# A change to a kernel

A Trainium2 kernel in raw Bass. Each change is traced through the code before it is run; then its result is given, and at the end why.

## The inputs

The reference program's inputs, by name, type and shape:

~~~text
L0_attn_x: float32 [16, 256, 128]
L0_attn_h_filter: float32 [4, 128]
L0_attn_g_filter: float32 [4, 128]
L0_attn_h_synth: float32 [4, 128]
L0_attn_g_synth: float32 [4, 128]
L0_attn_norm_gamma: float32 [128]
L0_attn_norm_beta: float32 [128]
L0_ffn_ln1_w: float32 [4, 128]
L0_ffn_ln2_w: float32 [4, 128]
L0_ffn_wq: float32 [4, 128, 1024]
L0_ffn_wk: float32 [4, 128, 256]
L0_ffn_wv: float32 [4, 128, 256]
L0_ffn_wo: float32 [4, 1024, 128]
L0_ffn_wr: float32 [4, 128, 8]
L0_ffn_wg: float32 [4, 8, 128, 256]
L0_ffn_wu: float32 [4, 8, 128, 256]
L0_ffn_wd: float32 [4, 8, 256, 128]
L0_c: float32 [16, 128]
L0_wmod: float32 [128, 768]
~~~

## The kernel

This version passes the check below. Parts that the changes do not touch are left out, as marked.

~~~python
from contextlib import ExitStack
import numpy as np
import concourse.bass as bass
from concourse import mybir
F32 = mybir.dt.float32
F32R = mybir.dt.float32r
BF16 = mybir.dt.bfloat16
U32 = mybir.dt.uint32
ALU = mybir.AluOpType
ACT = mybir.ActivationFunctionType
AX = mybir.AxisListType.X
P = 128
B, S, C = 16, 256, 128
NT = B * S // P
ST = S // P
L, NH, NKV, HD, FF, NE = 4, 16, 4, 64, 256, 8
TAPS = 4
LH = 8
EPS = 1e-5
ATTN_EPS = 1e-6
NEG = -8.0e9
# ... lines 22 to 28 stand in the diff
    ang = (pos[:, None] * inv).astype(np.float32)
    emb = np.concatenate([ang, ang], axis=-1)
    cos, sin = np.cos(emb).astype(np.float32), np.sin(emb).astype(np.float32)
    sin[:, :HD // 2] *= -1.0
# ... lines 33 to 47 stand in the diff
    def take(self, *shape):
        n = int(np.prod(shape))
        ap = self.t[:, self.at:self.at + n]
        self.at += n
        assert self.at <= self.size, self.at
        if len(shape) == 2:
            ap = ap.rearrange("p (a b) -> p a b", a=shape[0])
        if len(shape) == 3:
            ap = ap.rearrange("p (a b c) -> p a b c", a=shape[0], b=shape[1])
        return ap
def bass_program(nc, I, out):
    ctx = ExitStack()
    with ctx:
        ARENA_AT, SIZE = 20480, 52200
        arena = Arena(nc.alloc_sbuf_tensor_at("arena", [P, SIZE], F32, offset=ARENA_AT), SIZE)
        def take_f32r(name, *shape):
            n = int(np.prod(shape))
            arena.at += -arena.at % 8
            t = nc.alloc_sbuf_tensor_at(name, [P, n], F32R, offset=ARENA_AT + 4 * arena.at)
            arena.take(n)
            return Arena(t, n).take(*shape)
        sel_exp = ctx.enter_context(nc.sbuf_tensor("sel_exp", [3 * NE, NE * P], BF16))
        comb_parts = ctx.enter_context(nc.sbuf_tensor("comb_parts", [P, 4, 3 * NE], BF16))
        combT = ctx.enter_context(nc.sbuf_tensor("combT", [3 * NE, PAIR], BF16))
        ident_bf = ctx.enter_context(nc.sbuf_tensor("ident_bf", [P, P], BF16))
        psum = ctx.enter_context(nc.psum_tensor("psum", [P, 8, 512], F32))
        sems = {}
        def sem(name):
            if name not in sems:
                sems[name] = ctx.enter_context(nc.semaphore(name))
            return sems[name]
# ... lines 79 to 81 left out
        consts = arena.take(K_END)
        ident = consts[:, K_ID:K_ID + P]
# ... lines 84 to 96 stand in the diff
        done_flags = arena.take(16)
        arena.at += -arena.at % 8
# ... lines 99 to 104 left out
        arena.at = before_moe_w
# ... lines 106 to 111 left out
        rows = arena.take(5, C)
# ... lines 113 to 134 left out
        arena.at = at_q
        xc_a = arena.take(NT, C)
        arena.at = at_q
        syn = arena.take(B, S)
        arena.at = at_q
        sq2 = arena.take(NT, C)
        sq = x
        arena.at = shared
        hT = arena.take(S)
        after_hT = arena.at
        xs = arena.take(ST, C)
        z = arena.take(ST, C)
# ... lines 147 to 159 stand in the diff
        negmax = arena.take(4, 8)
        rowsum = arena.take(4, 8)
# ... lines 162 to 173 stand in the diff
        junk2 = arena.take(4, C)
        ms2 = arena.take(4)
# ... lines 176 to 191 left out
        RING = 4
# ... lines 193 to 199 left out
        arena.at = SIZE - 3 * NE * FF - 8
        assert arena.at >= max(experts_end, attention_end)
        w_hi = [take_f32r(f"w{m}_hi", NE * FF) for m in range(3)]
        arena.at = before_moe_w
# ... lines 204 to 215 left out
        def _(sp):
            def load(dst, src, name):
                sp.dma_start(dst, src).then_inc(sem(name), 16)
# ... lines 219 to 224 left out
            for q, n in enumerate(["h_filter", "g_filter", "h_synth", "g_synth"]):
                load(filt[:, q, :], I[n + "_T"], "filt_in")
            for q, n in enumerate(["L0_attn_norm_gamma", "L0_attn_norm_beta"]):
                load(gamma_beta[0:B, q, :], I[n].rearrange("(a c) -> a c", a=1).partition_broadcast(B), "rows_in")
            load(sel_seq[0:B].rearrange("p b m -> p (b m)"), I["sel_seq"], "rows_in")
            load(lnw[:, 0, :], I["ln1_T"], "small_in")
# ... lines 231 to 240 stand in the diff
                sp.dma_start(wu, I["L0_ffn_wu"][d].rearrange("l e h f -> (l h) e f")).then_inc(sem("wmoe_in"), 16)
                wdv = I["L0_ffn_wd"][d].rearrange("l e (f p) n -> (l p) e f n", p=P)
                for f in range(2):
                    sp.dma_start(wd[:, :, f, :], wdv[:, :, f, :]).then_inc(sem("wmoe_in"), 16)
                sp.dma_start(wr, I["L0_ffn_wr"][d].rearrange("l h n -> (l h) n")).then_inc(sem("wmoe_in"), 16)
# ... lines 246 to 248 left out
            with sp.Fori(0, L - 1) as l:
                phase_done(sp, 1 + 2 * l)
                attn_weights(l + 1)
                phase_done(sp, 2 + 2 * l)
                moe_weights(l + 1)
            ov = out.rearrange("b (t p) c -> p (b t) c", p=P)
            for q in range(4):
# ... lines 256 to 299 stand in the diff
        def all_pairs(eng, l, experts):
            experts(l * NP_, 0, 0, True, False)
# ... lines 302 to 306 left out
        def _(pe):
            T = nc.tensor
# ... lines 309 to 314 left out
            for b in range(B):
# ... lines 316 to 320 left out
                for t in range(ST):
                    mm = T.transpose(psum[:, b % 2, t * P:(t + 1) * P], xc_a[:, b * ST + t, :], ident)
# ... lines 323 to 343 left out
            for g in range(8):
                mm = T.transpose(psum[:, 4 + g // 4, (g % 4) * P:(g % 4 + 1) * P],
# ... lines 346 to 348 left out
            for b in range(B):
                r = slice(64 * (b % 2), 64 * (b % 2) + 64)
                bank = [6, 7][b // 8] if b % 2 == 0 else [0, 1][b // 8]
                mm = T.matmul(psum[:, bank, (b // 2 % 4) * P:(b // 2 % 4 + 1) * P], q_tok[r, b // 2, :], v_tok[r, b // 2, :],
# ... lines 353 to 358 left out
            for b in range(B):
                mm = T.matmul(psum[:, 4 + b // 8, (b % 8) * 64:(b % 8 + 1) * 64], zmat[:, b, :], qf[:, b, :],
                              start=True, stop=True)
            mm.then_inc(sem("numden_mm"), 1)
            for b in range(B):
                pe.wait_ge(sem("syn_ready"), 1)
                if b >= 4:
                    pe.wait_ge(sem("yt_copied"), b - 3)
                bank = [0, 1, 6, 7][b % 4]
# ... lines 368 to 389 stand in the diff
                    bank_is_free(i + 1)
# ... lines 391 to 403 stand in the diff
                    mm.then_inc(sem("t_full"), 1)
                weigh(q, 0, n)
                weigh(q, 2, n).then_inc(sem("o_full"), 1)
            def weigh(q, i, n):
                pe.wait_ge(sem("t_free"), 1 + n + i + 2)
                c0 = 128 * i
                def head(h, tile):
# ... lines 411 to 419 stand in the diff
                head(0, 1)
                return head(1, 1)
            def turn_h(sg, n, k, started):
                pe.wait_ge(sem("z_ready"), 1 + sg + 1)
                if started:
                    pe.wait_ge(sem("t_free"), 1 + t_waited(n, k))
# ... lines 426 to 449 stand in the diff
                for t in range(ST):
# ... lines 451 to 474 stand in the diff
                for t in range(ST):
                    for c in range(NH // 2):
# ... lines 477 to 490 stand in the diff
                if not first:
# ... lines 492 to 505 stand in the diff
                        prepare(l * NP_, q - 2, False, sg)
                        attend(4 * sg + q, q, n + T_LAST[q], T_LAST[q])
                    k = s_place(S_END, True)
                    project_out(sg, k, s_waited(sg, k))
            PREP_AT_PE = {2: 0, 4: 1, 8: 2, 10: 3, 11: 4, 12: 5, 13: 6, 14: 7, 15: 8}
            OWN_AT_PE = {0: 9, 1: 10}
            def prepare(pg, step, running=True, last_sg=None):
                if step == 0:
                    pe.wait_ge(sem("z2_ready"), 1 + pg + 1)
                    if not running:
                        pe.wait_ge(sem("s_free"), 1 + s_index(last_sg, s_place(S_HEAD[3] + 3, True)) + 1)
                    pe.wait_ge(sem("comb_bc_ready"), 1 + NE * pg - (1 if running else 0))
                    for t in range(4):
                        mm = T.transpose(psum[:, prep_bank(running, 0), t * P:(t + 1) * P], z2[:, t, :], ident)
                    mm.then_inc(sem("h2T_mm"), 1)
                if step == 1:
                    pe.wait_ge(sem("h2T_ready"), pg + 1)
                    pe.wait_ge(sem("comb_bc_ready"), 1 + NE * pg)
                    for t in range(4):
                        mm = T.matmul(psum[:, prep_bank(running, 1), t * NE:(t + 1) * NE], h2T[:, t * P:(t + 1) * P], wr,
                                      start=True, stop=True)
                    mm.then_inc(sem("logits_mm"), 1)
                if step == 2:
                    pe.wait_ge(sem("comb_ready"), pg + 1)
                    for t in range(4):
                        mm = T.transpose(psum[0:3 * NE, 6, t * 64:(t + 1) * 64].bitcast(BF16), comb_parts[:, t, :],
# ... lines 532 to 584 left out
            with pe.Fori(0, L) as l:
# ... lines 586 to 598 stand in the diff
                    prepare(l * NP_, step, False)
# ... lines 600 to 602 left out
        def _(act):
            A = nc.scalar
            act.wait_ge(sem("pool_const"), 2)
            for name in ACT_FROM_ONE:
                A.copy(done_flags[:, 0:1], done_flags[:, 5:6]).then_inc(sem(name), 1)
                act.wait_ge(sem(name), 1)
            act.wait_ge(sem("c_in"), 16)
            A.activation(scT, cT, ACT.Silu).then_inc(sem("silu_c"), 1)
# ... lines 611 to 640 left out
            def exps(qg, q):
                act.wait_ge(sem("negmax_ready"), qg + 1)
                for k in range(8):
                    i, t = k // 2, k % 2
                    a = probs[:, q, i, 0:P] if t == 0 else probs[:, q, i, P:3 * P]
                    ins = A.activation(a, a, ACT.Exp, bias=negmax[:, q, k:k + 1], accum_out=rowsum[:, q, k:k + 1])
                ins.then_inc(sem("exp_done"), 1)
            def copy_probs(q, n, k):
                for i in range(4):
                    act.wait_ge(sem("t_full"), n + i + 1)
                    A.copy(probsT[:, 4 * (q % 2) + i, :], psum[:, t_bank(k + i), 0:3 * P]).then_inc(sem("t_free"), 1)
            def copy_h(n, k):
# ... lines 653 to 672 stand in the diff
                    c = bass.ds(s * W_PIECE, W_PIECE)
                    A.copy(w_hi[m][:, c], w_all[m][:, c]).then_inc(sem("w_hi_ready"), 1)
            def sequence(l, s, first, last):
                sg = l * B + s
                n = t_index(sg, 0)
                new = T_LAST if last else T_NEW
                if not first:
                    copy_probs(2, n + T_OLD[2], T_OLD[2])
                exps(4 * sg, 0)
                if not first:
                    copy_probs(3, n + T_OLD[3], T_OLD[3])
                exps(4 * sg + 1, 1)
# ... lines 685 to 696 stand in the diff
                    prepare(l * NP_, 0, 0, False)
                    for q in (2, 3):
                        copy_probs(q, n + T_LAST[q], T_LAST[q])
                    prepare(l * NP_, 1, 0, False)
            PREP_AT_ACT = {3: 0, 5: 1, 11: 3, 12: 4, 13: 5, 14: 6, 15: 7}
            OWN_AT_ACT = {0: 8, 1: 9, 2: 10}
            def prepare(pg, step, par, running=True):
                if step == 0:
                    act.wait_ge(sem("h2T_mm"), pg + 1)
                    A.mul(h2_hi[:, par, :], psum[:, prep_bank(running, 0), :], lnw_now[:, 1:2])
                    A.mul(h2T, psum[:, prep_bank(running, 0), :], lnw_now[:, 1:2]).then_inc(sem("h2T_ready"), 1)
# ... lines 708 to 742 left out
            with act.Fori(0, L) as l:
# ... lines 744 to 755 stand in the diff
                for step in range(3, 8):
                    prepare(l * NP_, step, 0)
                all_pairs(act, l, experts)
                A.copy(done_flags[:, 0:1], done_flags[:, 5:6]).then_inc(sem("phase_end"), 1)
        @block.gpsimd
        def _(pool):
            G = nc.gpsimd
            G.dma_start(sel_exp[:, :], I["sel_exp"]).then_inc(sem("sel_exp_in"), 16)
            G.memset(minus_half, -0.5).then_inc(sem("pool_const"), 1)
            G.memset(done_flags[:, 5:8], 0.0).then_inc(sem("pool_const"), 1)
# ... lines 766 to 769 left out
            for a, n in ((hp, S), (low1, S // 2), (high1, S // 2), (low2, S // 4), (high2, S // 4)):
                G.memset(a[:, :, 0:1], 0.0)
                ins = G.memset(a[:, :, n + 1:a.shape[-1]], 0.0)
# ... lines 773 to 779 left out
            G.memset(done_flags[:, 1:2], 0.0).then_inc(sem("phase_end"), 1)
            def load_x(sg, s):
                pool.wait_ge(sem("z_ready"), 1 + sg)
                G.tensor_tensor(done_flags[:, 6:7], done_flags[:, 7:8], done_flags[:, 7:8], ALU.add)
                G.tensor_copy(xs, x[:, bass.ds(s * ST, ST), :]).then_inc(sem("xs_ready"), 1)
            def root(sg):
                pool.wait_ge(sem("ms_ready"), sg + 1)
                G.tensor_tensor(rstd, ms, minus_half[:, 0:ST], ALU.pow).then_inc(sem("rstd_ready"), 1)
            def normalise(qg, q):
                pool.wait_ge(sem("rinv_ready"), qg + 1)
                r = rinv[:, q, :].rearrange("p (i t) -> p i t", t=2)
                for t in range(2):
# ... lines 792 to 807 stand in the diff
                if not first:
                    normalise(4 * sg - 1, 3)
                if not last:
                    root(sg + 1)
                normalise(4 * sg, 0)
                if last:
                    prepare(l * NP_, 0, 0)
# ... lines 815 to 821 stand in the diff
            def prepare(pg, p, step):
                if step == 0:
                    pool.wait_ge(sem("z2_ready"), 1 + pg)
                    G.tensor_tensor(done_flags[:, 6:7], done_flags[:, 7:8], done_flags[:, 7:8], ALU.add)
                    G.tensor_copy(xs2, x[:, bass.ds(p * 4, 4), :]).then_inc(sem("xs2_ready"), 1)
                if step == 1:
                    pool.wait_ge(sem("ms2_ready"), pg + 1)
                    G.tensor_tensor(rstd2, ms2, minus_half[:, 0:4], ALU.pow).then_inc(sem("rstd2_ready"), 1)
# ... lines 830 to 840 left out
            with pool.Fori(0, L) as l:
                phase_done(pool, 2 * l)
                pool.wait_ge(sem("small_in"), 32)
                for j in range(2):
                    ins = G.tensor_copy(lnw_now[:, j:j + 1], lnw[:, j, bass.ds(l, 1)])
# ... lines 846 to 855 stand in the diff
                G.memset(done_flags[:, 1:2], 0.0).then_inc(sem("phase_end"), 1)
        @block.vector
        def _(dve):
            V = nc.vector
            class Steps:
                def __init__(self, base):
                    self.base, self.n = base, 0
                def __call__(self, ins):
                    ins.then_inc(sem("dve_step"), 1)
# ... lines 865 to 1011 left out
            def mean_square(sg):
                dve.wait_ge(sem("xs_ready"), sg + 1)
                for t in range(ST):
                    ins = V.tensor_tensor_reduce(junk[:, t, :], xs[:, t, :], xs[:, t, :], 1.0 / C, EPS, ALU.mult, ALU.add,
                                                 ms[:, t:t + 1])
                ins.then_inc(sem("ms_ready"), 1)
            def scale_rows(sg):
                dve.wait_ge(sem("rstd_ready"), sg + 1)
                for t in range(ST):
# ... lines 1021 to 1056 stand in the diff
            def copy_v(n):
                dve.wait_ge(sem("s_full"), n + 1)
                V.tensor_copy(v.rearrange("p t c -> p (t c)"), psum[:, s_bank(S_V), :]).then_inc(sem("s_free"), 1)
            def mask_and_max(sg, q, first, last):
                for i in range(4):
                    k = s_place(S_HEAD[q] + i, last)
                    n = s_index(sg, k, first)
                    dve.wait_ge(sem("s_full"), n + 1)
# ... lines 1065 to 1069 left out
                                           rowmax[:, q, 2 * i + 1:2 * i + 2]).then_inc(sem("s_free"), 1)
                dve.wait_ge(sem("s_free"), 1 + n + 1)
                V.tensor_scalar(negmax[:, q, :], rowmax[:, q, :], -1.0, None, ALU.mult) \
                    .then_inc(sem("negmax_ready"), 1)
            def invert(qg, q):
                dve.wait_ge(sem("exp_done"), qg + 1)
                V.reciprocal(rinv[:, q, :], rowsum[:, q, :]).then_inc(sem("rinv_ready"), 1)
            def copy_o(qg, q):
                dve.wait_ge(sem("o_full"), qg + 1)
                V.tensor_copy(oT[:, 2 * q:2 * q + 2, :].rearrange("p a b -> p (a b)"), psum[:, O_BANK, :]) \
                    .then_inc(sem("o_free"), 1)
            def update_x(sg, s, k, n):
                dve.wait_ge(sem("s_full"), n + 1)
                xv = x[:, bass.ds(s * ST, ST), :]
                V.tensor_tensor(xv, xv, psum[:, s_bank(k), 0:S].rearrange("p (t c) -> p t c", t=ST), ALU.add) \
# ... lines 1085 to 1095 stand in the diff
                    c = bass.ds(s * W_PIECE, W_PIECE)
                    V.tensor_tensor(w_lo[m][:, c], w_all[m][:, c], w_hi[m][:, c].bitcast(F32), ALU.subtract) \
                        .then_inc(sem("w_lo_ready"), 1)
            def sequence(l, s, first, last):
                sg = l * B + s
                mask_and_max(sg, 0, first, last)
                if not first:
                    invert(4 * sg - 1, 3)
                    copy_o(4 * sg - 2, 2)
                if not last:
                    mean_square(sg + 1)
                mask_and_max(sg, 1, first, last)
                invert(4 * sg, 0)
                if not last:
                    scale_rows(sg + 1)
                if not first:
                    copy_o(4 * sg - 1, 3)
                copy_v(s_index(sg, S_V, first))
                invert(4 * sg + 1, 1)
                if not first:
                    update_x(sg - 1, s - 1, S_OUT, s_index(sg, S_OUT))
                if not last:
                    low_h_rows(sg + 1, t_index(sg, T_H))
                else:
                    prepare(l * NP_, 0, 0)
                mask_and_max(sg, 2, first, last)
# ... lines 1122 to 1133 stand in the diff
                    invert(4 * sg + 3, 3)
                    copy_o(4 * sg + 2, 2)
                    prepare(l * NP_, 5, 0)
                    prepare(l * NP_, 2, 0, False)
                    copy_o(4 * sg + 3, 3)
                    k = s_place(S_END, True)
                    update_x(sg, s, k, s_index(sg, k))
                    prepare(l * NP_, 3, 0)
            PREP_STEPS = 15
            def prepare(pg, part, par, running=True):
                st = Steps(STEPS0 + pg * PREP_STEPS)
                if part == 0:
                    dve.wait_ge(sem("xs2_ready"), pg + 1)
                    for t in range(4):
                        ins = V.tensor_tensor_reduce(junk2[:, t, :], xs2[:, t, :], xs2[:, t, :], 1.0 / C, EPS,
# ... lines 1149 to 1151 left out
                if part == 1:
                    dve.wait_ge(sem("rstd2_ready"), pg + 1)
                    for t in range(4):
                        ins = V.tensor_scalar(z2[:, t, :], xs2[:, t, :], rstd2[:, t:t + 1], None, ALU.mult)
# ... lines 1156 to 1227 left out
            with dve.Fori(0, L) as l:
                phase_done(dve, 2 * l)
# ... lines 1230 to 1242 stand in the diff
                prepare(l * NP_, 4, 0)
                all_pairs(dve, l, experts)
# ... lines 1245 to 1247 left out
            for q in range(4):
                xq = seqs(x)[:, q * NQ:(q + 1) * NQ]
                gq = gb_rows[:, q * NQ:(q + 1) * NQ, :].rearrange("p b (a c) -> p b a c", a=1)
                V.tensor_tensor(xq, xq, gq.broadcast_to([P, NQ, ST, C]), ALU.mult).then_inc(sem("out_gated"), 1)
                dve.wait_ge(sem("out_gated"), q + 1)
                V.tensor_tensor(seqs(x1)[:, q * NQ:(q + 1) * NQ], seqs(x1)[:, q * NQ:(q + 1) * NQ], xq, ALU.add) \
                    .then_inc(sem("out_ready"), 1)
def kernel(**inputs):
    import concourse.bacc as _bacc
# ... lines 1257 to 1270 stand in the diff
        a = np.ascontiguousarray(a)
        arrays["in_" + n] = a
        aps[n] = nc.dram_tensor("in_" + n, a.shape, mybir.dt.from_np(a.dtype), kind="ExternalInput").ap()
    out = nc.dram_tensor("out_0", (B, S, C), F32, kind="ExternalOutput").ap()
# ... lines 1275 to 1277 left out
~~~

## The check

Each version is built for the chip and then run in the instruction-level simulator with its race detector on. The run must end, and the outputs must be finite and agree with the reference within bounds. A version can fail by a data race, a semaphore race, a deadlock, NaN or inf, wrong values, a read of memory that it has not written, or a refusal by the build. The simulator fills memory that was never written with NaN and refuses most reads of bytes that still belong to an earlier tile.

## Change 1, to the kernel above

~~~diff
--- before.py
+++ after.py
@@ -22,7 +22,8 @@
 SCALE = HD ** -0.5
 PAIR = 2 * S
 NP_ = B * S // PAIR
-K_ID, K_MASK, K_COS, K_SIN, K_BD, K_IOTA, K_END = 0, 128, 384, 512, 640, 768, 776
+QK_COLS = 2 * (NH + NKV) * HD
+K_ID, K_MASK, K_BD, K_IOTA, K_COS, K_SIN, K_END = 0, 128, 384, 512, 520, 776, 1032
 def shape_constants():
     pos = np.arange(S, dtype=np.float32)
     inv = (1.0 / np.float32(10000.0) ** (np.arange(0, HD, 2, dtype=np.float32) / np.float32(HD))).astype(np.float32)
@@ -33,15 +34,23 @@
     k = np.zeros((P, K_END), np.float32)
     k[:, K_ID:K_ID + P] = np.eye(P)
     k[:, K_MASK + P:K_MASK + 2 * P] = np.where(np.tril(np.ones((P, P))) > 0, 0.0, NEG)
-    for t in range(ST):
-        k[:, K_COS + t * HD:K_COS + (t + 1) * HD] = cos[t * P:(t + 1) * P]
-        k[:, K_SIN + t * HD:K_SIN + (t + 1) * HD] = sin[t * P:(t + 1) * P]
+    k[:, K_COS:K_COS + S] = np.concatenate([cos, cos], axis=1).T
+    k[:, K_SIN:K_SIN + S] = np.concatenate([sin, sin], axis=1).T
     g = np.arange(P) // LH
     k[:, K_BD:K_BD + P] = g[:, None] == g[None, :]
     k[:, K_IOTA:K_IOTA + NE] = np.arange(NE)
     sel_seq = np.repeat(np.eye(B, dtype=np.float32), P, axis=1)
     sel_exp = np.repeat(np.tile(np.eye(NE, dtype=np.float32), (3, 1)), P, axis=1)
     return k, sel_seq, sel_exp
+def head_blocks(w):
+    n = w.shape[-1] // HD
+    r = n // NKV
+    lead = w.shape[:-1]
+    order = w.reshape(*lead, NKV // 2, 2, r, HD)
+    return np.swapaxes(order, -3, -2).reshape(*lead, n * HD)
+def other_half(w):
+    lead = w.shape[:-1]
+    return w.reshape(*lead, w.shape[-1] // HD, 2, HD // 2)[..., ::-1, :].reshape(w.shape)
 class Arena:
     def __init__(self, tensor, size):
         self.t, self.size, self.at = tensor, size, 0
@@ -84,13 +93,14 @@
         mask = consts[:, K_MASK:K_MASK + 2 * P]
         blockdiag = consts[:, K_BD:K_BD + P]
         iota8 = consts[:, K_IOTA:K_IOTA + NE]
+        cosT = consts[:, K_COS:K_COS + S]
+        sinT = consts[:, K_SIN:K_SIN + S]
         lnw = arena.take(2, L)
         lnw_now = arena.take(2)
         minus_half = arena.take(NT)
         arena.at += -arena.at % 8
         at_wq = arena.at
-        wq = arena.take(NH * HD)
-        wk = arena.take(NKV * HD)
+        wqk = arena.take(QK_COLS)
         wv = arena.take(NKV * HD)
         wo = arena.take(NH // 2, C)
         wr = arena.take(NE)
@@ -147,13 +157,12 @@
         junk = arena.take(ST, C)
         ms = arena.take(ST)
         rstd = arena.take(ST)
-        qk_raw = arena.take(5, 512)
-        rope_b = arena.take(4, 512)
-        qr = arena.take(ST, NH * HD)
-        kr = arena.take(ST, NKV * 2 * HD)
+        ROPE_RING = 3
+        own_part = arena.take(ROPE_RING, 512)
+        turned_part = arena.take(ROPE_RING, 512)
+        QKT = [arena.take(2 + NH // 2, S)]
         next_qk_end = arena.at
-        QT = arena.take(NH // 2, S)
-        KT = arena.take(2, NKV, S)
+        QKT.append(arena.take(2 + NH // 2, S))
         v = arena.take(ST, NKV * HD)
         probs = arena.take(4, 4, 3 * P)
         rowmax = arena.take(4, 8)
@@ -162,12 +171,12 @@
         rinv = arena.take(4, 8)
         probsT = arena.take(8, 3 * P)
         oT = arena.take(NH // 2, S)
-        wq_hi = take_f32r("wq_hi", NH * HD)
+        wqk_hi = take_f32r("wqk_hi", QK_COLS)
         h_hi = take_f32r("h_hi", S)
         h_lo = take_f32r("h_lo", S)
         attention_end = arena.at
         arena.at = at_wq
-        wq_lo = take_f32r("wq_lo", NH * HD)
+        wqk_lo = take_f32r("wqk_lo", QK_COLS)
         arena.at = after_hT
         xs2 = arena.take(4, C)
         z2 = arena.take(4, C)
@@ -231,10 +240,9 @@
             load(lnw[:, 1, :], I["ln2_T"], "small_in")
             def attn_weights(l):
                 d = bass.ds(l, 1) if not isinstance(l, int) else slice(l, l + 1)
-                sp.dma_start(wq, I["L0_ffn_wq"][d].rearrange("l h n -> (l h) n")).then_inc(sem("wattn_in"), 16)
-                sp.dma_start(wk, I["L0_ffn_wk"][d].rearrange("l h n -> (l h) n")).then_inc(sem("wattn_in"), 16)
+                sp.dma_start(wqk, I["wqk"][d].rearrange("l h n -> (l h) n")).then_inc(sem("wattn_in"), 16)
                 sp.dma_start(wv, I["L0_ffn_wv"][d].rearrange("l h n -> (l h) n")).then_inc(sem("wattn_in"), 16)
-                sp.dma_start(wo, I["L0_ffn_wo"][d].rearrange("l (c p) n -> (l p) c n", p=P)).then_inc(sem("wattn_in"), 16)
+                sp.dma_start(wo, I["wo_blocks"][d].rearrange("l (c p) n -> (l p) c n", p=P)).then_inc(sem("wattn_in"), 16)
             def moe_weights(l):
                 d = bass.ds(l, 1) if not isinstance(l, int) else slice(l, l + 1)
                 sp.dma_start(wg, I["L0_ffn_wg"][d].rearrange("l e h f -> (l h) e f")).then_inc(sem("wmoe_in"), 16)
@@ -256,44 +264,39 @@
                 sp.wait_ge(sem("out_ready"), q + 1)
                 sp.dma_start(ov[:, q * 8:(q + 1) * 8, :], x1[:, q * 8:(q + 1) * 8, :]).then_inc(sem("out_written"), 16)
             sp.wait_ge(sem("out_written"), 64)
-        N_ATTN_W, N_MOE_W = 4 * 16, 5 * 16
+        N_ATTN_W, N_MOE_W = 3 * 16, 5 * 16
         S_BANK, T_BANK, O_BANK = 0, 4, 7
-        S_PER, T_PER = NH + 7, NH + 7
-        S_HEAD = {0: 0, 1: 4, 2: 10, 3: 19}
-        S_V, S_OUT, S_QK, S_END = 8, 9, 14, 23
-        T_OLD, T_H, T_NEW, T_QK = {2: 0, 3: 4}, 8, {0: 9, 1: 19}, 13
-        T_FIRST = T_PER - 6
+        N_QK = 10
+        S_PER, T_PER = NH + 2 + N_QK, NH + 1
+        S_HEAD = {0: 0, 1: 4, 2: 10, 3: 14 + N_QK}
+        S_V, S_OUT, S_QK, S_END = 8, 9, 14, 18 + N_QK
+        T_OLD, T_H, T_NEW = {2: 0, 3: 4}, 8, {0: 9, 1: 13}
         T_LAST = {0: 8, 1: 12, 2: 16, 3: 20}
-        S_FIRST = S_END - 5
         def s_place(k, last):
-            return k - 5 if last and k >= S_QK else k
+            return k - N_QK if last and k >= S_QK else k
         def s_bank(k):
             return S_BANK + k % 4
         def s_index(sg, k, first=False):
-            return sg * S_PER + (5 if first and k < S_OUT else 4) + k
-        def s_waited(sg, k, first=False, last=False):
-            lag = 3 if k < 3 or (first and k > S_OUT) else 4
+            return sg * S_PER + (N_QK if first and k < S_OUT else N_QK - 1) + k
+        def s_waited(sg, k, first=False):
+            lag = 3 if first and k > S_OUT else 4
             return s_index(sg, k, first) - lag + 1
         def t_index(sg, k):
-            return sg * T_PER - 1 + k
+            return sg * T_PER - (T_H - 1) + k
         def t_waited(n, k):
             return n - (1 if k < 2 else 2)
-        def t_turned(sg, first):
-            return sg * T_PER + 7 if first else t_index(sg, 0) - 4
         def t_bank(k):
             return T_BANK + k % 3
         def half(h):
             return slice(h * NT // 2, (h + 1) * NT // 2)
         def prep_bank(running, k):
             return (5 if running else 0) + k
-        def as_heads(a):
-            return a.rearrange("p (t j e) -> p t j e", t=ST, j=NKV)
-        def k_copy(d):
-            return kr.rearrange("p t (j d e) -> p t j d e", j=NKV, d=2)[:, :, :, d, :]
+        def kv_head(q, half):
+            return 2 * (q // 2) + half
         def middle_sequences(eng, sequence):
             with eng.Fori(0, (B - 2) // 2) as i:
                 for j in (1, 2):
-                    sequence(2 * i + j)
+                    sequence(2 * i + j, j % 2)
         NU = 2 * NE
         DOWN_LAG = 4
         ROUND_LAG = 2
@@ -368,22 +371,17 @@
                 for t in range(ST):
                     mm = T.transpose(psum[:, bank, t * P:(t + 1) * P], syn[:, b, t * P:(t + 1) * P], ident)
                 mm.then_inc(sem("yt_mm"), 1)
-            def scores(sg, q, first, last):
-                if q == 0:
-                    pe.wait_ge(sem("t_free"), 1 + t_turned(sg, first))
-                    pe.wait_ge(sem("k_odd_copied"), 2 * (sg + 1))
+            def scores(sg, par, q, first, last):
+                pe.wait_ge(sem("rope_done"), 1 + 5 * sg + 2 + q)
                 def place(i):
                     return s_place(S_HEAD[q] + i, last)
                 def bank_is_free(i):
-                    if q == 3 and not last:
-                        pe.wait_ge(sem("qk_copied"), 5 * (sg + 1) + 2 + i)
-                    else:
-                        pe.wait_ge(sem("s_free"), 1 + s_waited(sg, place(i), first))
+                    pe.wait_ge(sem("s_free"), 1 + s_waited(sg, place(i), first))
                 def product(i, rows, keys):
                     r = slice(64 * (i % 2), 64 * (i % 2) + 64)
                     out = psum[:, s_bank(place(i)), 0:P] if rows == 0 else psum[:, s_bank(place(i)), P:3 * P]
-                    return T.matmul(out, QT[r, (4 * q + i) // 2, rows * P:(rows + 1) * P], KT[r, i % 2, q, 0:keys],
-                                    start=True, stop=True)
+                    return T.matmul(out, QKT[par][r, 2 + 2 * q + i // 2, rows * P:(rows + 1) * P],
+                                    QKT[par][r, q // 2, 0:keys], start=True, stop=True)
                 for i in (0, 2):
                     bank_is_free(i)
                     product(i, 0, P)
@@ -391,13 +389,11 @@
                     product(i + 1, 0, P)
                     product(i, 1, 2 * P).then_inc(sem("s_full"), 1)
                     product(i + 1, 1, 2 * P).then_inc(sem("s_full"), 1)
-            def attend(qg, q, n, k, after_k=None):
+            def attend(qg, q, n, k):
                 pe.wait_ge(sem("probs_ready"), qg + 1)
                 pe.wait_ge(sem("o_free"), 1 + qg)
                 for i in range(4):
                     pe.wait_ge(sem("t_free"), 1 + t_waited(n + i, k + i))
-                    if after_k is not None and i in (1, 2):
-                        pe.wait_ge(sem("k_odd_copied"), 2 * after_k + i)
                     for j in range(3):
                         mm = T.transpose(psum[:, t_bank(k + i), j * P:(j + 1) * P],
                                          probs[:, q, i, j * P:(j + 1) * P], ident)
@@ -411,9 +407,9 @@
                     r = slice(64 * h, 64 * h + 64)
                     pt = probsT[:, 4 * (q % 2) + i + h, :]
                     if tile == 0:
-                        return T.matmul(psum[r, O_BANK, c0:c0 + S], v[:, 0, q * HD:(q + 1) * HD], pt[:, 0:S],
+                        return T.matmul(psum[r, O_BANK, c0:c0 + S], v[:, 0, kv_head(q, h) * HD:(kv_head(q, h) + 1) * HD], pt[:, 0:S],
                                         start=True, stop=False, skip_group_check=True)
-                    return T.matmul(psum[r, O_BANK, c0 + P:c0 + S], v[:, 1, q * HD:(q + 1) * HD], pt[:, S:S + P],
+                    return T.matmul(psum[r, O_BANK, c0 + P:c0 + S], v[:, 1, kv_head(q, h) * HD:(kv_head(q, h) + 1) * HD], pt[:, S:S + P],
                                     start=False, stop=True, skip_group_check=True)
                 head(0, 0)
                 head(1, 0)
@@ -426,24 +422,20 @@
                 for t in range(ST):
                     mm = T.transpose(psum[:, t_bank(k), t * P:(t + 1) * P], z[:, t, :], ident)
                 mm.then_inc(sem("t_full"), 1)
-            def project_qk(sg, h_n, n, k0, first):
+            def project_qk(sg, h_n, now=None, now_first=False):
                 pe.wait_ge(sem("t_free"), 1 + h_n + 1)
                 pe.wait_ge(sem("h_lo_ready"), sg + 1)
-                for u in range(5):
-                    if u == 4:
-                        pe.wait_ge(sem("qk_copied"), 5 * sg + 1)
-                    elif not first:
-                        pe.wait_ge(sem("s_free"), 1 + n + u - 3)
-                    bank = s_bank(k0 + u)
-                    if u < 4:
-                        rows, cols = slice(u // 2 * P, (u // 2 + 1) * P), slice(u % 2 * 512, (u % 2 + 1) * 512)
-                        T.matmul(psum[:, bank, :], h_hi[:, rows], wq_hi[:, cols], start=True, stop=False)
-                        T.matmul(psum[:, bank, :], h_hi[:, rows], wq_lo[:, cols], start=False, stop=False)
-                        mm = T.matmul(psum[:, bank, :], h_lo[:, rows], wq_hi[:, cols], start=False, stop=True)
-                    else:
-                        for t in range(ST):
-                            mm = T.matmul(psum[:, bank, t * 256:(t + 1) * 256], hT[:, t * P:(t + 1) * P], wk,
-                                          start=True, stop=True)
+                for m in range(N_QK):
+                    if now is not None:
+                        pe.wait_ge(sem("s_free"), 1 + s_waited(now, S_QK + m, now_first))
+                    elif m >= 4:
+                        pe.wait_ge(sem("s_free"), 1 + sg * S_PER + m - 3)
+                    for i in range(2):
+                        out = psum[:, s_bank(S_QK + m), i * S:(i + 1) * S]
+                        cols = slice((2 * m + i) * P, (2 * m + i + 1) * P)
+                        T.matmul(out, wqk_hi[:, cols], h_hi, start=True, stop=False)
+                        T.matmul(out, wqk_lo[:, cols], h_hi, start=False, stop=False)
+                        mm = T.matmul(out, wqk_hi[:, cols], h_lo, start=False, stop=True)
                     mm.then_inc(sem("s_full"), 1)
             def project_v(sg, first):
                 pe.wait_ge(sem("s_free"), 1 + s_waited(sg, S_V, first))
@@ -451,24 +443,6 @@
                     mm = T.matmul(psum[:, s_bank(S_V), t * 256:(t + 1) * 256], hT[:, t * P:(t + 1) * P], wv,
                                   start=True, stop=True)
                 mm.then_inc(sem("s_full"), 1)
-            def turn_qk(sg, n, k0, first=False):
-                for u in range(6):
-                    if u == 0:
-                        pe.wait_ge(sem("rope_done"), 1 + 5 * sg + 4)
-                    if u == 4:
-                        pe.wait_ge(sem("rope_done"), 1 + 5 * sg + 5)
-                        pe.wait_ge(sem("k_copy_ready"), sg + 1)
-                    if u >= 2 or not first:
-                        pe.wait_ge(sem("t_free"), 1 + n + u - 2)
-                    for i in range(2):
-                        for t in range(ST):
-                            if u < 4:
-                                src = qr[:, t, (2 * u + i) * P:(2 * u + i + 1) * P]
-                            else:
-                                src = kr[:, t, (2 * (u - 4) + i) * P:(2 * (u - 4) + i + 1) * P]
-                            mm = T.transpose(psum[:, t_bank(k0 + u), (2 * i + t) * P:(2 * i + t + 1) * P],
-                                             src, ident)
-                    mm.then_inc(sem("t_full"), 1)
             def project_out(sg, k, waited):
                 pe.wait_ge(sem("o_free"), 1 + 4 * sg + 4)
                 pe.wait_ge(sem("s_free"), 1 + waited)
@@ -477,14 +451,14 @@
                         mm = T.matmul(psum[:, s_bank(k), t * P:(t + 1) * P], oT[:, c, t * P:(t + 1) * P], wo[:, c, :],
                                       start=(c == 0), stop=(c == NH // 2 - 1))
                 mm.then_inc(sem("s_full"), 1)
-            def sequence(l, s, first, last):
+            def sequence(l, s, par, first, last):
                 sg = l * B + s
                 n = t_index(sg, 0)
                 new = T_LAST if last else T_NEW
-                scores(sg, 0, first, last)
+                scores(sg, par, 0, first, last)
                 if not first:
                     attend(4 * sg - 2, 2, n + T_OLD[2], T_OLD[2])
-                scores(sg, 1, first, last)
+                scores(sg, par, 1, first, last)
                 if not first:
                     attend(4 * sg - 1, 3, n + T_OLD[3], T_OLD[3])
                 project_v(sg, first)
@@ -492,14 +466,12 @@
                     project_out(sg - 1, S_OUT, s_waited(sg, S_OUT))
                 if not last:
                     turn_h(sg + 1, n + T_H, T_H, True)
-                scores(sg, 2, first, last)
+                scores(sg, par, 2, first, last)
                 if not last:
-                    project_qk(sg + 1, n + T_H, s_index(sg, S_QK), S_QK, False)
+                    project_qk(sg + 1, n + T_H, sg, first)
                 attend(4 * sg, 0, n + new[0], new[0])
-                scores(sg, 3, first, last)
-                if not last:
-                    turn_qk(sg + 1, n + T_QK, T_QK)
-                attend(4 * sg + 1, 1, n + new[1], new[1], None if last else sg + 1)
+                scores(sg, par, 3, first, last)
+                attend(4 * sg + 1, 1, n + new[1], new[1])
                 if last:
                     pe.wait_ge(sem("wmoe_in"), N_MOE_W * (l + 1))
                     for q in (2, 3):
@@ -586,13 +558,12 @@
                 phase_done(pe, 2 * l)
                 pe.wait_ge(sem("wattn_in"), N_ATTN_W * (l + 1))
                 s0 = l * B
-                turn_h(s0, s0 * T_PER, T_FIRST - 1, False)
-                pe.wait_ge(sem("wq_lo_ready"), l + 1)
-                project_qk(s0, s0 * T_PER, s0 * S_PER, S_FIRST, True)
-                turn_qk(s0, s0 * T_PER + 1, T_FIRST, True)
-                sequence(l, 0, True, False)
-                middle_sequences(pe, lambda s: sequence(l, s, False, False))
-                sequence(l, B - 1, False, True)
+                turn_h(s0, s0 * T_PER, T_H - 1, False)
+                pe.wait_ge(sem("wqk_lo_ready"), l + 1)
+                project_qk(s0, s0 * T_PER)
+                sequence(l, 0, 0, True, False)
+                middle_sequences(pe, lambda s, par: sequence(l, s, par, False, False))
+                sequence(l, B - 1, 1, False, True)
                 phase_done(pe, 1 + 2 * l)
                 pe.wait_ge(sem("wmoe_in"), N_MOE_W * (l + 1))
                 for step in range(2, 9):
@@ -653,20 +624,6 @@
                 act.wait_ge(sem("t_full"), n + 1)
                 A.mul(h_hi, psum[:, t_bank(k), 0:S], lnw_now[:, 0:1])
                 A.mul(hT, psum[:, t_bank(k), 0:S], lnw_now[:, 0:1]).then_inc(sem("t_free"), 1)
-            def copy_raw(n, k):
-                for u in range(5):
-                    act.wait_ge(sem("s_full"), n + u + 1)
-                    A.copy(qk_raw[:, u, :], psum[:, s_bank(k + u), :]).then_inc(sem("qk_copied"), 1)
-            def copy_qk(n, k):
-                for u in range(6):
-                    act.wait_ge(sem("t_full"), n + u + 1)
-                    src = psum[:, t_bank(k + u), :]
-                    if u < 4:
-                        ins = A.copy(QT[:, 2 * u:2 * u + 2, :].rearrange("p a b -> p (a b)"), src)
-                    else:
-                        ins = A.copy(KT[0:64, 0, 2 * (u - 4):2 * (u - 4) + 2, :].rearrange("p a b -> p (a b)"),
-                                     src[0:64])
-                    ins.then_inc(sem("t_free"), 1)
             def round_weights(l, s):
                 act.wait_ge(sem("wmoe_in"), N_MOE_W * (l + 1))
                 for m in range(3):
@@ -685,12 +642,8 @@
                 if not last:
                     copy_h(n + T_H, T_H)
                 round_weights(l, s)
-                if not last:
-                    copy_raw(s_index(sg, S_QK), S_QK)
                 copy_probs(0, n + new[0], new[0])
                 exps(4 * sg + 2, 2)
-                if not last:
-                    copy_qk(n + T_QK, T_QK)
                 copy_probs(1, n + new[1], new[1])
                 exps(4 * sg + 3, 3)
                 if last:
@@ -744,12 +697,10 @@
                 phase_done(act, 2 * l)
                 s0 = l * B
                 act.wait_ge(sem("wattn_in"), N_ATTN_W * (l + 1))
-                A.copy(wq_hi, wq).then_inc(sem("wq_hi_ready"), 1)
-                copy_h(s0 * T_PER, T_FIRST - 1)
-                copy_raw(s0 * S_PER, S_FIRST)
-                copy_qk(s0 * T_PER + 1, T_FIRST)
+                A.copy(wqk_hi, wqk).then_inc(sem("wqk_hi_ready"), 1)
+                copy_h(s0 * T_PER, T_H - 1)
                 sequence(l, 0, True, False)
-                middle_sequences(act, lambda s: sequence(l, s, False, False))
+                middle_sequences(act, lambda s, par: sequence(l, s, False, False))
                 sequence(l, B - 1, False, True)
                 A.copy(done_flags[:, 0:1], done_flags[:, 5:6]).then_inc(sem("phase_end"), 1)
                 phase_done(act, 1 + 2 * l)
@@ -792,16 +743,13 @@
                     a = probs[:, q, :, 0:P] if t == 0 else probs[:, q, :, P:3 * P]
                     ins = G.tensor_tensor(a, a, r[:, :, t:t + 1].broadcast_to([P, 4, P * (t + 1)]), ALU.mult)
                 ins.then_inc(sem("probs_ready"), 1)
-            def rope_adds(sg, n):
+            def rope_adds(sg, n, par):
                 for u in range(5):
-                    pool.wait_ge(sem("s_free"), 1 + n + u + 1)
-                    a, b = qk_raw[:, u, :], rope_b[:, u % 4, :]
-                    if u < 4:
-                        G.tensor_tensor(qr[:, u // 2, (u % 2) * 512:(u % 2 + 1) * 512], a, b, ALU.add) \
-                            .then_inc(sem("rope_done"), 1)
-                    else:
-                        G.tensor_tensor(k_copy(0), as_heads(a), as_heads(b), ALU.add).then_inc(sem("rope_done"), 1)
-            def sequence(l, s, first, last):
+                    pool.wait_ge(sem("s_free"), 1 + n + 2 * u + 2)
+                    G.tensor_tensor(QKT[par][:, 2 * u:2 * u + 2, :].rearrange("p a b -> p (a b)"),
+                                    own_part[:, u % ROPE_RING, :], turned_part[:, u % ROPE_RING, :], ALU.add) \
+                        .then_inc(sem("rope_done"), 1)
+            def sequence(l, s, par, first, last):
                 sg = l * B + s
                 if not last:
                     load_x(sg + 1, s + 1)
@@ -815,7 +763,7 @@
                     prepare(l * NP_, 0, 1)
                 normalise(4 * sg + 1, 1)
                 if not last:
-                    rope_adds(sg + 1, s_index(sg, S_QK))
+                    rope_adds(sg + 1, s_index(sg, S_QK, first), 1 - par)
                 normalise(4 * sg + 2, 2)
                 if last:
                     normalise(4 * sg + 3, 3)
@@ -846,10 +794,10 @@
                 s0 = l * B
                 load_x(s0, 0)
                 root(s0)
-                rope_adds(s0, s0 * S_PER)
-                sequence(l, 0, True, False)
-                middle_sequences(pool, lambda s: sequence(l, s, False, False))
-                sequence(l, B - 1, False, True)
+                rope_adds(s0, s0 * S_PER, 0)
+                sequence(l, 0, 0, True, False)
+                middle_sequences(pool, lambda s, par: sequence(l, s, par, False, False))
+                sequence(l, B - 1, 1, False, True)
                 G.memset(done_flags[:, 1:2], 0.0).then_inc(sem("phase_end"), 1)
                 phase_done(pool, 1 + 2 * l)
                 all_pairs(pool, l, experts)
@@ -1021,36 +969,16 @@
                     ins = V.tensor_scalar(z[:, t, :], xs[:, t, :], rstd[:, t:t + 1], None, ALU.mult)
                 ins.then_inc(sem("z_ready"), 1)
             def rope(sg, n):
-                def turned_half(u):
-                    parts = [(slice(0, 512), u // 2, 8)] if u < 4 else [(slice(0, 256), 0, 4), (slice(256, 512), 1, 4)]
-                    hf = HD // 2
-                    for sl, t, nh in parts:
-                        src = qk_raw[:, u, sl].rearrange("p (h d) -> p h d", h=nh)
-                        dst = rope_b[:, u % 4, sl].rearrange("p (h d) -> p h d", h=nh)
-                        sin = consts[:, K_SIN + t * HD:K_SIN + (t + 1) * HD].rearrange("p (a d) -> p a d", a=1)
-                        V.tensor_tensor(dst[:, :, 0:hf], src[:, :, hf:HD], sin[:, :, 0:hf].broadcast_to([P, nh, hf]),
-                                        ALU.mult)
-                        ins = V.tensor_tensor(dst[:, :, hf:HD], src[:, :, 0:hf],
-                                              sin[:, :, hf:HD].broadcast_to([P, nh, hf]), ALU.mult)
-                    ins.then_inc(sem("rope_turned"), 1)
-                def own_part(u):
-                    dve.wait_ge(sem("rope_turned"), 5 * sg + u + 1)
-                    parts = [(slice(0, 512), u // 2, 8)] if u < 4 else [(slice(0, 256), 0, 4), (slice(256, 512), 1, 4)]
-                    for sl, t, nh in parts:
-                        src = qk_raw[:, u, sl].rearrange("p (h d) -> p h d", h=nh)
-                        cos = consts[:, K_COS + t * HD:K_COS + (t + 1) * HD].rearrange("p (a d) -> p a d", a=1)
-                        ins = V.tensor_tensor(src, src, cos.broadcast_to([P, nh, HD]), ALU.mult)
-                    ins.then_inc(sem("s_free"), 1)
+                def by_table(dst, m, table):
+                    dve.wait_ge(sem("s_full"), n + m + 1)
+                    V.tensor_tensor(dst.rearrange("p (i s) -> p i s", i=2),
+                                    psum[:, s_bank(S_QK + m), :].rearrange("p (i s) -> p i s", i=2),
+                                    table.rearrange("p (i s) -> p i s", i=1).broadcast_to([P, 2, S]),
+                                    ALU.mult).then_inc(sem("s_free"), 1)
                 for u in range(5):
-                    dve.wait_ge(sem("qk_copied"), 5 * sg + u + 1)
-                    dve.wait_ge(sem("rope_done"), 1 + 5 * sg + max(u - 3, 0))
-                    turned_half(u)
-                    if u >= 1:
-                        own_part(u - 1)
-                own_part(4)
-                dve.wait_ge(sem("s_free"), 1 + n + 5)
-                V.tensor_tensor(k_copy(1), as_heads(qk_raw[:, 4, :]), as_heads(rope_b[:, 0, :]), ALU.add) \
-                    .then_inc(sem("k_copy_ready"), 1)
+                    dve.wait_ge(sem("rope_done"), 1 + 5 * sg + max(u - ROPE_RING + 1, 0))
+                    by_table(own_part[:, u % ROPE_RING, :], 2 * u, cosT)
+                    by_table(turned_part[:, u % ROPE_RING, :], 2 * u + 1, sinT)
             def low_h_rows(sg, n):
                 dve.wait_ge(sem("t_free"), 1 + n + 1)
                 V.tensor_tensor(h_lo, hT, h_hi.bitcast(F32), ALU.subtract).then_inc(sem("h_lo_ready"), 1)
@@ -1085,11 +1013,6 @@
                     .then_inc(sem("s_free"), 1)
                 dve.wait_ge(sem("s_free"), 1 + n + 1)
                 V.tensor_scalar(xv, xv, 100.0, -100.0, ALU.min, ALU.max)
-            def copy_k_odd(sg, n, k):
-                for u in (4, 5):
-                    dve.wait_ge(sem("t_full"), n + u + 1)
-                    V.tensor_copy(KT[64:P, 1, 2 * (u - 4):2 * (u - 4) + 2, :].rearrange("p a b -> p (a b)"),
-                                  psum[64:P, t_bank(k + u), :]).then_inc(sem("k_odd_copied"), 1)
             def low_weights(sg, s):
                 for m in range(3):
                     dve.wait_ge(sem("w_hi_ready"), 3 * sg + m + 1)
@@ -1122,12 +1045,10 @@
                 if last:
                     prepare(l * NP_, 1, 0)
                 if not last:
-                    rope(sg + 1, s_index(sg, S_QK))
+                    rope(sg + 1, s_index(sg, S_QK, first))
                 copy_o(4 * sg, 0)
                 mask_and_max(sg, 3, first, last)
                 invert(4 * sg + 2, 2)
-                if not last:
-                    copy_k_odd(sg + 1, t_index(sg, T_QK), T_QK)
                 low_weights(sg, s)
                 copy_o(4 * sg + 1, 1)
                 if last:
@@ -1230,13 +1151,12 @@
                 s0 = l * B
                 mean_square(s0)
                 scale_rows(s0)
-                dve.wait_ge(sem("wq_hi_ready"), l + 1)
-                V.tensor_tensor(wq_lo, wq, wq_hi.bitcast(F32), ALU.subtract).then_inc(sem("wq_lo_ready"), 1)
+                dve.wait_ge(sem("wqk_hi_ready"), l + 1)
+                V.tensor_tensor(wqk_lo, wqk, wqk_hi.bitcast(F32), ALU.subtract).then_inc(sem("wqk_lo_ready"), 1)
                 low_h_rows(s0, s0 * T_PER)
                 rope(s0, s0 * S_PER)
-                copy_k_odd(s0, s0 * T_PER + 1, T_FIRST)
                 sequence(l, 0, True, False)
-                middle_sequences(dve, lambda s: sequence(l, s, False, False))
+                middle_sequences(dve, lambda s, par: sequence(l, s, False, False))
                 sequence(l, B - 1, False, True)
                 V.memset(done_flags[:, 2:3], 0.0).then_inc(sem("phase_end"), 1)
                 phase_done(dve, 1 + 2 * l)
@@ -1257,14 +1177,19 @@
     from concourse.bass_utils import run_bass_kernel_spmd as _run
     nc = _bacc.Bacc("TRN2", target_bir_lowering=False, num_devices=1)
     k, sel_seq, sel_exp = shape_constants()
-    given = {n: inputs[n] for n in ("L0_attn_x", "L0_wmod", "L0_attn_norm_gamma", "L0_attn_norm_beta", "L0_ffn_wq",
-                                    "L0_ffn_wk", "L0_ffn_wv", "L0_ffn_wo", "L0_ffn_wr", "L0_ffn_wg", "L0_ffn_wu",
+    given = {n: inputs[n] for n in ("L0_attn_x", "L0_wmod", "L0_attn_norm_gamma", "L0_attn_norm_beta",
+                                    "L0_ffn_wv", "L0_ffn_wr", "L0_ffn_wg", "L0_ffn_wu",
                                     "L0_ffn_wd")}
     given["cT"] = np.asarray(inputs["L0_c"]).T
     for n in ("h_filter", "g_filter", "h_synth", "g_synth"):
         given[n + "_T"] = np.asarray(inputs["L0_attn_" + n]).T
     given["ln1_T"] = np.asarray(inputs["L0_ffn_ln1_w"]).T
     given["ln2_T"] = np.asarray(inputs["L0_ffn_ln2_w"]).T
+    wq, wk = (head_blocks(np.asarray(inputs[n])) for n in ("L0_ffn_wq", "L0_ffn_wk"))
+    wo = np.asarray(inputs["L0_ffn_wo"])
+    given["wo_blocks"] = np.swapaxes(head_blocks(np.swapaxes(wo, 1, 2)), 1, 2)
+    units = [w[..., i * 2 * P:(i + 1) * 2 * P] for w in (wk, wq) for i in range(w.shape[-1] // (2 * P))]
+    given["wqk"] = np.concatenate([half for w in units for half in (w, other_half(w))], axis=-1)
     given.update(consts=k, sel_seq=sel_seq, sel_exp=sel_exp)
     arrays, aps = {}, {}
     for n, a in given.items():
~~~

### Trace

1. The hunks in order.
   - Constants are reordered: cos and sin become [128,256] tables and K_END goes from 776 to 1032. `head_blocks` and `other_half` are new.
   - `wqk` (2560 columns) replaces `wq` and `wk`.
   - `own_part` and `turned_part` are rings of 3, and there are two `QKT` buffers. `wqk_hi` and `wqk_lo` replace `wq_hi` and `wq_lo`.
   - The DMA makes three attention loads.
   - The place and index arithmetic changes, and a parity is passed along.
   - PE: scores, attend, `project_qk`, with `turn_qk` removed.
   - ACT: the raw and QK copies are removed.
   - Pool: `rope_adds`. DVE: `rope`, with `copy_k_odd` removed.
   - The host builds `wqk` and `wo_blocks`.

2. Tables. ID ends at 128, MASK at 384, BD at 512, IOTA at 520, COS at 776, SIN at 1032. `np.concatenate([cos, cos], axis=1).T` is [128,256], so row p holds cos for dim p%64. The sign is already on sin dims 0..31. `other_half` gives column j the weight of j+32 mod 64. Own·cos + turned·sin is therefore the rotation. The shapes and values are consistent.

3. Head order. For K, r=1 and the order stays 0,1,2,3: slot 0 holds kv 0 and 1, slot 1 holds kv 2 and 3. For Q, r=4, and each pair block interleaves kv 2b and 2b+1 over four slots. Scores read Q slot `2 + 2*q + i//2` and K slot `q//2` with the same row half. For q=1, i=3 that is Q slot 5, K slot 0, rows 64..127: kv 1 on both sides. `kv_head(1,1)`=1 picks the same V. The output rows take the same block order, and `wo_blocks` permutes wo's rows by `head_blocks`. These agree.

4. Weight columns. `units` gives one K unit and four Q units, each 256 own then 256 turned columns. `project_qk` takes `(2*m + i)*P`. For m=2u this starts at 512u (own), for m=2u+1 at 512u+256 (turned). Each output is 128 by 256 fp32, two to a 2 KiB bank. The first half's group has ended before the second's start clears bits, so no open sum is lost. Both operands are F32R, and the `wqk_lo_ready` and `h_lo_ready` waits cover them.

5. Do the S indices stay dense? S_PER = 28.
   - First sequence, relative to 28·s0: initial QK 0..9, q0 10..13, q1 14..17, V 18, q2 19..22, next QK 23..32, q3 33..36.
   - Next sequence: k=0 gives 28+9=37.
   - Last sequence: place 28 becomes 18 and index 27, so the next layer begins at 28.
   - DVE increments in this order: rope, mask 0, mask 1, `copy_v`, `update_x`, mask 2, rope, mask 3. No index is skipped.

6. S banks are k%4. Initial m=6 uses bank (14+6)%4=0 at index 6. First k=0 is index 10 in bank 0 and waits s_free ≥ 1+7, so index 6 is freed. First k=10 is index 19 in bank 2. Its previous user k=6 is index 16, and lag 3 waits for exactly that. First QK m=0 is index 23 and waits for index 20, stricter than the needed 19. k=13 waits for index 19, already signalled full. Middle k=0 at 28sg+9 follows k=24 of the sequence before at 28sg+5: lag 4 exactly. The initial `m - 3` waits for index m-4. Every reuse is covered.

7. T indices, T_PER = 17. Initial turn is index 0, k=7, bank 5. Then T_H is 1, q0 2..5, q1 6..9, and the next sequence starts at 10. k=0 (bank 4) follows k=15, two indices earlier, and `k < 2` waits n-1, which frees index n-2. k=1 follows k=16 likewise. k=3 follows k=0 at lag 3. The last sequence ends at sg·17+16. ACT copies in PE's order: q2, q3, h, q0, q1. This holds.

8. Rope ring. DVE waits rope_done ≥ 1+5sg+max(u-2,0). At u=3, slot 0 needs unit 0 added, so the count 5sg+1 is right; u=4 needs unit 1. Pool waits s_free ≥ 1+n+2u+2, so indices n+2u and n+2u+1 are both complete. Scores q waits 1+5sg+2+q: K plus Q units 0..q. Each read has its writer.

9. Can `QKT[1-par]` be overwritten while scores of sg-1 read it? Pool's s_free wait follows DVE's wait on s_full of the new QK matmuls, which PE issues after those scores. The Trainium skill's TensorE page says matmuls start and complete in program order, so this closes. Parities: s=0→0, 1→1, 2→0, ..., 14→0, 15→1, and `1 - par` matches each.

10. Can the engines block one another? In the first layer PE's m=4 needs DVE rope unit 0, DVE u=3 needs Pool unit 0, and Pool has passed `load_x` and `root`. In a middle sequence Pool reaches `rope_adds` after `normalise(4*sg + 1, 1)`. The matching `invert` is ahead of rope on DVE, and ACT's exps 0 and 1 precede `copy_h`. `copy_o(4*sg, 0)` needs attend 0, which PE issues after `project_qk`; rope stands before that copy on DVE. No cycle appears.

11. Removed waits. `k_odd_copied`, `qk_copied`, `k_copy_ready` and `rope_turned` guarded buffers that are gone. h_hi's next overwrite by ACT waits on t_full of a later `turn_h`, behind `project_qk` on PE. h_lo's next write waits on t_free after that. Both close.

12. Space. Consts add 256, wqk 1280 and wqk_hi 1536 words. The QK region goes from 11776 to 8192, saving 3584. attention_end moves by -512. experts_end may rise by up to 1536 words; its lines are left out, so its margin to 46048 cannot be formed. The span from after_hT to next_qk_end shrinks from 8452 to 6404 words; its user is left out too. In the last sequence QKT[1] is live and lies above that mark, while QKT[0] is dead.

13. Operands. `by_table` has one PSUM input, one SBUF table and an SBUF fp32 output, legal for VectorE. Pool's add touches only SBUF. `wqk_lo` overlays `wqk` at the same aligned address, elementwise, after ACT's copy has signalled. N_ATTN_W = 48 matches three loads.

14. Weighing. No fault follows from the printed lines. The riskiest new access is Pool's write into the other QKT buffer, closed by `pool.wait_ge(sem("s_free"), 1 + n + 2 * u + 2)`. The leftover doubts are the unseen space marks and the K projection's move from plain fp32 to the three-term split, which keeps the cross terms. The forecast is a pass.

Verdict before the run: it passes the check (chance of passing: 80 in 100).

### Result

The version passed the check. It also gave the right result on a Trainium2 chip.

## Why change 1 passed

A near version failed with a data race:

~~~text
PsumBankConflict: PSUM bank conflict (core 0): PE WRITE(psum) and the earlier DVE READ(psum) both use PSUM bank 2, partitions 0-31, and nothing orders them: the earlier instruction is DVE instruction #146 and engine PE is only synchronized with DVE instructions through #145.
Prior Instruction I-5469 : DVE TensorTensor wait:S[s_full]>=R[DVE_tmp_5466] out=[dt.float32@arena_49_set+22356:[[52200, 128], [1, 512]]] in=[dt.float32@psum_set+1024:[[4096, 128], [1, 512]], dt.float32@arena_49_set+10760:[[52200, 128], [0, 2], [1, 256]]] op=AluOpType.mult  update:S[s_free]++1
[cut]
~~~

From that version to this one:

~~~diff
--- before.py
+++ after.py
@@ -429,4 +429,6 @@
                     if now is not None:
                         pe.wait_ge(sem("s_free"), 1 + s_waited(now, S_QK + m, now_first))
+                    elif m >= 4:
+                        pe.wait_ge(sem("s_free"), 1 + sg * S_PER + m - 3)
                     for i in range(2):
                         out = psum[:, s_bank(S_QK + m), i * S:(i + 1) * S]
~~~

The easiest place to break is the first `project_qk` of a layer, called with no `now`. Its ten units m = 0..9 go to `s_bank(S_QK + m)`, that is `S_BANK + (14 + m) % 4`, so m = 4 returns to bank 2, which m = 0 used. DVE now multiplies straight out of these banks, so PE must wait for DVE.

The line that keeps it right is `pe.wait_ge(sem("s_free"), 1 + sg * S_PER + m - 3)` under `elif m >= 4`. `s_free` starts each layer's count one above `sg * S_PER`; m = 4 therefore waits until index 0 is freed, and m waits for index m-4, the bank's last user. Later calls pass `now` and wait through `s_waited`.

The near version lacks exactly these two lines. Its message names a PE write and a DVE read of PSUM bank 2, read at `psum_set+1024` (2 × 512), in a multiply that waits on `s_full` and increments `s_free`: a `by_table` with even m. The pair is likely the m = 0 read and the m = 4 write.

The deciding rule is the message's: two engines in one PSUM bank and partitions need an order. The Trainium skill's PSUM page agrees, and says the hardware raises an error rather than stalling.

The trace in hindsight. The forecast was right. Step 6 decided it: "The initial `m - 3` waits for index m-4" is the very wait that the near version lacks, and its bank and index counts recount correctly. Step 14 names the Pool write into the other `QKT` buffer as riskiest, while the near run broke at the S banks.

Step 11 is false: "guarded buffers that are gone". `qk_copied` also freed S banks, in `scores` for q = 3 and in `project_qk` for u = 4, and `k_odd_copied` also freed T banks in `attend`. Those banks remain; the `s_free` and `t_free` waits of steps 6 and 7 now cover them.

Step 12 rested on left-out lines for `experts_end` and the user of `next_qk_end`; the pass settles both for this build, and the K projection's precision within the check's bounds.

To carry over. When an engine starts reading PSUM directly in place of a copy by another engine, check every writer of that bank ring, the first call's special branch included, for a wait on the reader that last used the bank.
